# A change to a kernel

A Trainium2 kernel in raw Bass. Each change is traced through the code before it is run; then its result is given, and at the end why.

## The inputs

From the reference program:

~~~python
kernel_name = 'mk_decoder_postln_d2_seqx_r4_4818c7'
~~~

The reference program's inputs, by name, type and shape:

~~~text
x: float32 [32, 128, 256]
ctx_1024: float32 [32, 128, 256]
L0_attn_Wg: float32 [256, 256]
L0_attn_bg: float32 [256]
L0_attn_Wv: float32 [256, 256]
L0_attn_bv: float32 [256]
L0_attn_Wo: float32 [256, 256]
L0_attn_bo: float32 [256]
L0_xattn_Wq: float32 [256, 256]
L0_xattn_bq: float32 [256]
L0_xattn_Wk: float32 [256, 256]
L0_xattn_bk: float32 [256]
L0_xattn_Wv: float32 [256, 256]
L0_xattn_bv: float32 [256]
L0_xattn_Wo: float32 [256, 256]
L0_xattn_bo: float32 [256]
L0_ffn_w_int8: int32 [256, 256]
L0_ffn_weight_scale: float32 []
L0_ffn_bias: float32 [256]
L1_attn_ln_w: float32 [256]
L1_attn_ln_b: float32 [256]
L1_attn_v_w: float32 [512, 256]
L1_attn_v_b: float32 [512]
L1_attn_mx_w: float32 [1152, 256]
L1_attn_mx_b: float32 [1152]
L1_attn_h_w: float32 [256, 512]
L1_attn_h_b: float32 [256]
L1_attn_qk_gamma: float32 [2, 128]
L1_attn_qk_beta: float32 [2, 128]
L1_attn_ema_delta: float32 [256, 16, 1]
L1_attn_ema_alpha: float32 [256, 16, 1]
L1_attn_ema_beta: float32 [256, 16, 1]
L1_attn_ema_gamma: float32 [256, 16]
L1_attn_ema_omega: float32 [256]
L1_attn_rb_alpha: float32 [1, 128]
L1_attn_rb_beta: float32 [1, 128]
L1_xattn_Wq: float32 [1024, 256]
L1_xattn_bq: float32 [1024]
L1_xattn_Wk: float32 [1024, 256]
L1_xattn_bk: float32 [1024]
L1_xattn_Wv: float32 [1024, 256]
L1_xattn_bv: float32 [1024]
L1_xattn_Wo: float32 [256, 1024]
L1_xattn_bo: float32 [256]
L1_ffn_router_w: float32 [8, 256]
L1_ffn_w1: float32 [8, 256, 1024]
L1_ffn_w2: float32 [8, 1024, 256]
~~~

## The kernel

This version passes the check below. Parts that the changes do not touch are left out, as marked.

~~~python
import math
from contextlib import ExitStack
import numpy as np
import concourse.bass as bass
from concourse import mybir
F32 = mybir.dt.float32
BF16 = mybir.dt.bfloat16
I32 = mybir.dt.int32
U32 = mybir.dt.uint32
ALU = mybir.AluOpType
ACT = mybir.ActivationFunctionType
AX = mybir.AxisListType
P = 128
B, S, D = 32, 128, 256
TILES = B * S // P
# ... lines 16 to 78 left out
    G, W = 4, 64
# ... lines 80 to 132 left out
class NormRoots:
# ... lines 134 to 158 left out
    def roots(self, act, first, last):
        act.wait_ge(self.inverted, last)
        at = slice(self.CHUNK * first, self.CHUNK * last)
        act.activation(self.rn[:, at, :], self.rn[:, at, :], ACT.Sqrt).then_inc(self.rooted, last - first)
# ... lines 163 to 168 left out
def l0_attn_project(nc, xt_in, xt, wgv, bgv, ema, gamma, omega, gv, norms, ident, identb, lpad, rpad, kp):
    NP = TILES // 2
    FIRSTS = [0, 1, 2, 4, 8, 12, 16, 20, 24, 28]
    with ExitStack() as stack:
# ... lines 173 to 197 left out
        with nc.Block() as block:
# ... lines 199 to 229 left out
            def _(act):
# ... lines 231 to 238 left out
                def exponentials():
                    act.wait_ge(arg_done, 1)
                    act.activation(ex[:, :, :, :], arg[:, :, :, :], ACT.Exp).then_inc(exp_done, 1)
                sigmoids()
                logarithms()
                exponentials()
                norms.roots(act, 0, norms.NC - 1)
# ... lines 246 to 305 left out
def l0_attn_heads(nc, x_in, xt, wgv, bgv, bvc, gv, norms, ident, lpad, rpad, kp, wo, bo, toep, ah, x_out, xs, xo, zero, zeroed):
    G = 4
# ... lines 308 to 310 left out
    with ExitStack() as stack:
# ... lines 312 to 350 left out
        def walk(steps):
            for s in range(-2, TILES + 8):
                for lag, g in steps:
                    if 0 <= s - lag < TILES:
                        g(s - lag)
# ... lines 356 to 359 left out
        with nc.Block() as block:
            @block.gpsimd
            def _(pool):
# ... lines 363 to 391 left out
                def bias_x(n):
# ... lines 393 to 397 left out
                def roots(g):
                    item_done(pool, mv_done, g, G)
                    slot_free(pool, normed, g, 2, G)
                    pool.tensor_tensor(lnm[:, g % 2, 2, :], mv[:, g % 2, :, 1], eps[:, :], ALU.add).then_inc(ln_step, 1)
                    pool.wait_ge(ln_step, 3 * g + 1)
                    pool.tensor_tensor(lnm[:, g % 2, 0, :], lnm[:, g % 2, 2, :], half[:, :], ALU.pow).then_inc(ln_step, 1)
                    pool.wait_ge(ln_step, 3 * g + 2)
                    pool.tensor_tensor(lnm[:, g % 2, 3, :], mv[:, g % 2, :, 0], lnm[:, g % 2, 0, :], ALU.mult).then_inc(ln_step, 1)
                    pool.wait_ge(ln_step, 3 * g + 3)
                    pool.tensor_tensor(lnm[:, g % 2, 1, :], lnm[:, g % 2, 3, :], neg[:, :], ALU.mult).then_inc(ln_done, 1)
                walk([(1, weigh_odd), (-2, pads), (0, lambda n: mask_c(n, 1)), (1, lambda n: mask_e(n, 0)), (1, lambda n: mask_e(n, 1)),
                      (2, bias_x), (3, last_of_group(roots)), (-1, lambda n: mask_c(n, 0))])
# ... lines 410 to 448 left out
            def _(dve):
# ... lines 450 to 496 left out
                def residual(n):
# ... lines 498 to 509 left out
                walk([(1, weigh_even), (0, lambda n: fold_bias() if n == 0 else None), (0, lambda n: correlate(n, 1)), (2, divide), (0, row_sums), (2, residual), (-1, lambda n: correlate(n, 0)), (0, fitness)])
            @block.tensor
            def _(pe):
# ... lines 513 to 519 left out
                def project_v(n):
# ... lines 521 to 542 left out
                def score(n, u):
# ... lines 544 to 560 left out
                def transpose_e(n, j):
                    i = 4 * n + j
                    item_done(pe, masked, 2 * n + j // 2)
                    if j == 0:
                        slot_free(pe, divided, n, 1)
                    elif j == 1 and n == 0:
                        pe.wait_ge(bo_done, 1)
                    elif j == 1:
                        slot_free(pe, residual_done, n, 1)
                    else:
                        pe.wait_ge(et_copied, i - 1)
                    for h in range(4):
                        last = pe.transpose(ps_e[j % 2][:, h, :], e[:, n % 2, j // 2, 4 * (j % 2) + h, :], ident[:, :])
                    last.then_inc(e_transposed, 1)
                def apply(n):
# ... lines 576 to 593 left out
                def multiply(n):
# ... lines 595 to 602 left out
                walk([(3, multiply), (2, lambda n: transpose_e(n, 0)), (0, project_v), (2, lambda n: transpose_e(n, 1)), (1, sum_inverse), (2, lambda n: transpose_e(n, 2)), (2, lambda n: transpose_e(n, 3)), (0, lambda n: score(n, 1)), (2, apply), (-1, transposes), (-1, lambda n: score(n, 0))])
            @block.scalar
            def _(act):
                norms.logarithms(act, LAST, norms.NC)
                norms.roots(act, LAST, norms.NC)
# ... lines 608 to 627 left out
                def exponentials(n, u):
                    i = 2 * n + u
                    item_done(act, weighted1 if u else weighted0, n)
                    slot_free(act, e_transposed, i, 4, 2)
                    act.activation(e[:, n % 2, u, :, :], wt[:, u, :, :], ACT.Exp).then_inc(exped, 1)
                def copy_et(n):
                    slot_free(act, applied, n, 1)
                    for j in range(4):
                        item_done(act, e_transposed, 4 * n + j)
                        act.activation(et[:, j // 2, 4 * (j % 2):4 * (j % 2) + 4, :], ps_e[j % 2][:, :, :], ACT.Copy).then_inc(et_copied, 1)
                def normalise(n):
# ... lines 639 to 643 left out
                walk([(8, normalise), (2, lambda n: exponentials(n, 1)), (0, lambda n: guard(n, 0)), (2, copy_et), (0, copy_v), (0, lambda n: guard(n, 1)), (1, lambda n: exponentials(n, 0)), (-1, copy_ops)])
        kit.clear_semaphores()
def l0_xattn(nc, x_in, ctx4, bv, bo, ah, kv, x_out):
    G = 4
    NG, GP, PAIRS = TILES // G, G * P, H // 2
    with ExitStack() as stack:
# ... lines 650 to 684 left out
                 "scored", "maxed", "shifted", "exped", "summed", "inverted", "e_scaled", "e_transposed", "et_copied", "applied",
                 "ot_copied", "multiplied", "x_biased", "residual_done", "stats_done", "mv_done", "ln_step", "ln_done", "normed")
        (band_set, band_cut, band_ready, biases_loaded, va_zeroed, set_,
         bkp_done, xt_ready, xt_copied, q_projected, k_projected, v_projected, q_biased, k_biased, v_biased,
         scored, maxed, shifted, exped, summed, inverted, e_scaled, e_transposed, et_copied, applied,
         ot_copied, multiplied, x_biased, residual_done, stats_done, mv_done, ln_step, ln_done, normed) = (kit.sem(n) for n in names)
        x_loaded = [kit.sem(f"x_loaded{b}") for b in range(3)]
        c_loaded = [kit.sem(f"c_loaded{b}") for b in range(2)]
        stored = [kit.sem(f"stored{u}") for u in range(2)]
        def rows(a, g):
            return a[G * g:G * g + G, :, :].rearrange("t p d -> p t d")
        def x_group(g):
            return x[:, g % 3, :, :] if g else ah.l0_x
        def ctx_group(g):
            return cxt[:, g % 2, :, :] if g else ah.l0_cxt
        def x_ready(eng, g):
            if g:
                item_done(eng, x_loaded[g % 3], (g - 1) // 3, 16)
            else:
                eng.wait_ge(ah.l0_x_loaded, 16)
        def ctx_ready(eng, g):
            if g:
                item_done(eng, c_loaded[g % 2], (g - 1) // 2, 16)
            else:
                eng.wait_ge(ah.l0_cx_loaded, 16)
        def walk(steps):
            for s in range(-G, TILES + 8):
                for lag, count, f in steps:
                    if 0 <= s - lag < count:
                        f(s - lag)
        def at_part(i, f):
            return (i - G, TILES, lambda n: f(n // G) if n % G == 0 else None)
        with nc.Block() as block:
            @block.gpsimd
            def _(pool):
                pool.memset(band[:, :, :], 0.0).then_inc(band_set, 1)
                pool.memset(swap[:, :, :, :], 0.0).then_inc(band_set, 1)
                pool.wait_ge(band_set, 2)
                pool.affine_select(out=band[:, :, :], in_=band[:, :, :], compare_op=ALU.is_ge, fill=-1e30, base=64,
                                   pattern=[[0, 4], [-1, P]], channel_multiplier=1).then_inc(band_cut, 1)
                pool.wait_ge(band_cut, 1)
                pool.affine_select(out=band[:, :, :], in_=band[:, :, :], compare_op=ALU.is_ge, fill=-1e30, base=64,
                                   pattern=[[0, 4], [1, P]], channel_multiplier=-1).then_inc(band_cut, 1)
                pool.affine_select(out=swap[:, 0, :, :], in_=swap[:, 0, :, :], compare_op=ALU.is_ge, fill=-1e30, base=0,
                                   pattern=[[0, 4], [1, P]], channel_multiplier=-1).then_inc(band_cut, 1)
                pool.affine_select(out=swap[:, 1, :, :], in_=swap[:, 1, :, :], compare_op=ALU.is_ge, fill=-1e30, base=0,
                                   pattern=[[0, 4], [-1, P]], channel_multiplier=1).then_inc(band_cut, 1)
                pool.memset(half[:, :], -0.5).then_inc(set_, 1)
                pool.memset(neg[:, :], -1.0).then_inc(set_, 1)
                pool.memset(eps[:, :], LN_EPS).then_inc(set_, 1)
                pool.wait_ge(set_, 3)
                pool.wait_ge(biases_loaded, 2 * 16)
                def bias_x(g):
                    x_ready(pool, g)
                    slot_free(pool, residual_done, g, 2, G)
                    pool.tensor_tensor(xb[:, g % 2, :, :], x_group(g), b_o[:, :].unsqueeze(1).to_broadcast([P, G, D]),
                                       ALU.add).then_inc(x_biased, 1)
                def scale_e(n):
                    for u in range(2):
                        item_done(pool, inverted, 2 * n + u)
                        pool.tensor_tensor(e[:, n % 2, u, :, :], e[:, n % 2, u, :, :], spread(ri[:, n % 2, u, :], P),
                                           ALU.mult).then_inc(e_scaled, 1)
                count = [0]
                def roots(g):
                    item_done(pool, mv_done, g, G)
                    slot_free(pool, normed, g, 2, G)
                    pool.tensor_tensor(ln[:, g % 2, 2, :], mv[:, g % 2, :, 1], eps[:, :], ALU.add).then_inc(ln_step, 1)
                    pool.wait_ge(ln_step, 3 * g + 1)
                    pool.tensor_tensor(ln[:, g % 2, 0, :], ln[:, g % 2, 2, :], half[:, :], ALU.pow).then_inc(ln_step, 1)
                    pool.wait_ge(ln_step, 3 * g + 2)
# ... lines 755 to 761 stand in the diff
                    slot_free(sp, x_biased, g, 3)
                    slot_free(sp, xt_ready, g, 3, 2)
                    sp.dma_start(x[:, g % 3, :, :], rows(x_in, g)).then_inc(x_loaded[g % 3], 16)
                    slot_free(sp, v_projected, g, 2, 2)
                    sp.dma_start(cxt[:, g % 2, :, :], ctx4[g, :, :].rearrange("p (k n) -> p k n", k=2)).then_inc(c_loaded[g % 2], 16)
                def store(g):
                    item_done(sp, normed, g, G)
                    sp.dma_start(rows(x_out, g), y[:, g % 2, :, :]).then_inc(stored[g % 2], 16)
                load(1)
                for dst, src in ((b_v[:, :], bcast(bv)), (b_o[:, :], bcast(bo))):
                    sp.dma_start(dst, src).then_inc(biases_loaded, 16)
                load(2)
                for g in range(NG):
                    if g + 3 < NG:
                        load(g + 3)
                    if g + 3 == NG:
                        kv.load_weights(sp)
                        for early in range(2):
                            kv.load_ctx(sp, early)
                    if g >= 1:
                        store(g - 1)
                store(NG - 1)
                for u in range(2):
                    sp.wait_ge(stored[u], 16 * NG // 2)
            @block.tensor
            def _(pe):
                def transposes(g):
                    x_ready(pe, g)
                    for i in range(2):
                        slot_free(pe, v_biased, 2 * g + i, 2, 2)
                        for t in range(G):
                            last = pe.transpose(ps_p[i][:, t * P:(t + 1) * P], x_group(g)[:, t, i * P:(i + 1) * P], ident[:, :])
                        last.then_inc(xt_ready, 1)
                def project_q(g):
                    if g == 0:
                        pe.wait_ge(ah.l0_loaded, ah.L0_LOADS)
                    pe.wait_ge(xt_copied, 2 * g + 2)
                    for c in range(2):
                        for k in range(2):
                            last = pe.matmul(ps_p[c][:, :], w_q[:, k, c * P:(c + 1) * P], xt[:, k, :], start=k == 0, stop=k == 1)
                        last.then_inc(q_projected, 1)
                def project_k(g):
                    ctx_ready(pe, g)
                    for c in range(2):
                        item_done(pe, q_biased, 2 * g + c)
                        for k in range(2):
                            last = pe.matmul(ps_p[c][:, :], w_k[:, k, c * P:(c + 1) * P], ctx_group(g)[:, k, :], start=k == 0, stop=k == 1)
                        last.then_inc(k_projected, 1)
                def project_v(g):
                    for i in range(2):
                        item_done(pe, k_biased, 2 * g + i, 2)
                        for t in range(2):
                            for k in range(2):
                                last = pe.matmul(ps_p[i][:, t * D:(t + 1) * D], ctx_group(g)[:, k, (2 * i + t) * P:(2 * i + t + 1) * P],
                                                 w_v[:, k, :], start=k == 0, stop=k == 1)
                        last.then_inc(v_projected, 1)
                def score(n):
                    g, t = n // G, n % G
                    if n == 0:
                        pe.wait_ge(band_ready, 2)
                    item_done(pe, k_biased, g, 4)
                    slot_free(pe, shifted, 2 * n + 1, 2)
                    for c in range(2):
                        for quarter in range(4):
                            u, q = quarter // 2, quarter % 2
                            at = slice(32 * quarter, 32 * quarter + 32)
                            pe.matmul(ps_s[u][:, q, 2 * c:2 * c + 2, :], qt[at, g % 2, c, t * P:(t + 1) * P],
                                      kt[at, g % 2, c, :, t * P:(t + 1) * P], start=c == 0, stop=False)
                    for u in range(2):
                        for q in range(2):
                            for lo in range(2):
                                rows64, keys64 = slice(64 * lo, 64 * lo + 64), slice(64 - 64 * lo, 128 - 64 * lo)
                                held = slice(64 * (lo ^ q), 64 * (lo ^ q) + 64)
                                last = pe.matmul(ps_s[u][rows64, q, :, keys64], identb[held, held], (swapb if q else bandb)[held, :, keys64],
                                                 start=False, stop=True)
                        last.then_inc(scored, 1)
                def transpose_e(n, parts):
                    for j in parts:
                        item_done(pe, e_scaled, 2 * n + j // 2)
                        if j == 0:
                            slot_free(pe, ot_copied, n, 1)
                        elif j == 1:
                            slot_free(pe, residual_done, n, 2)
                        else:
                            pe.wait_ge(et_copied, 4 * n + j - 1)
                        for i in range(4):
                            last = pe.transpose(ps_e[j % 2][:, i, :], e[:, n % 2, j // 2, 4 * (j % 2) + i, :], ident[:, :])
                        last.then_inc(e_transposed, 1)
                def apply(n):
                    item_done(pe, et_copied, n, 4)
                    item_done(pe, v_biased, n // G, G)
                    for c in range(2):
                        for odd in range(2):
                            for j in range(4):
                                last = pe.matmul(ps_e[0][32 * j:32 * j + 32, c, :],
                                                 va[:, n // G % 2, n % G, 4 * c + j, odd:odd + 2, :].rearrange("p a d -> p (a d)"),
                                                 et[:, j, 2 * c + odd, :], start=odd == 0, stop=odd == 1)
                    last.then_inc(applied, 1)
                def multiply(n):
                    item_done(pe, ot_copied, n)
                    if n + 1 < TILES:
                        pe.wait_ge(et_copied, 4 * (n + 1) + 4)
                    else:
                        slot_free(pe, residual_done, n, 1)
                    for c in range(2):
                        last = pe.matmul(ps_e[1][:, 0:2, :].rearrange("p a b -> p (a b)"), ot[:, n % 2, c, :], w_o[:, c, :],
                                         start=c == 0, stop=c == 1)
                    last.then_inc(multiplied, 1)
                def early(n):
# ... lines 871 to 878 stand in the diff
                act.wait_ge(band_cut, 4)
                act.activation(swapb[0:64, :, :], swap[0:64, 0, :, :], ACT.Copy)
                act.activation(swapb[64:128, :, :], swap[64:128, 1, :, :], ACT.Copy).then_inc(band_ready, 1)
                act.activation(bandb[:, :, :], band[:, :, :], ACT.Copy).then_inc(band_ready, 1)
                def copy_xt(g):
                    slot_free(act, q_projected, g, 1, 2)
                    for i in range(2):
                        item_done(act, xt_ready, 2 * g + i)
                        act.activation(xt[:, i, :], ps_p[i][:, :], ACT.Copy).then_inc(xt_copied, 1)
                def bias_q(g):
                    slot_free(act, scored, g, 2, 2 * G)
                    for c in range(2):
                        item_done(act, q_projected, 2 * g + c)
                        act.activation(qt[:, g % 2, c, :], ps_p[c][:, :], ACT.Identity, bias=b_q[:, c:c + 1]).then_inc(q_biased, 1)
                def bias_k(g):
                    if g == 0:
                        act.wait_ge(bkp_done, 1)
                    for c in range(2):
                        item_done(act, k_projected, 2 * g + c)
                        for odd in range(2):
                            act.activation(kt[:, g % 2, c, odd, :], ps_p[c][:, :], ACT.Identity, bias=b_kp[:, odd, c:c + 1],
                                           scale=par[:, odd:odd + 1]).then_inc(k_biased, 1)
                def exponentials(n, u):
                    slot_free(act, e_transposed, n, 2, 4)
                    item_done(act, shifted, 2 * n + u)
                    act.activation(e[:, n % 2, u, :, :], sx[:, u, :, :], ACT.Exp, scale=HD ** -0.5).then_inc(exped, 1)
                def copy_et(n, parts):
                    slot_free(act, applied, n, 1)
                    for j in parts:
                        item_done(act, e_transposed, 4 * n + j)
                        act.activation(et[:, j, :, :], ps_e[j % 2][:, :, :], ACT.Copy).then_inc(et_copied, 1)
                def copy_ot(n):
                    item_done(act, applied, n)
                    slot_free(act, multiplied, n, 2)
                    act.activation(ot[:, n % 2, :, :], ps_e[0][:, 0:2, :], ACT.Copy).then_inc(ot_copied, 1)
                def normalise(n):
                    g, t = n // G, n % G
                    item_done(act, ln_done, g)
# ... lines 917 to 924 stand in the diff
            def _(dve):
                dve.memset(va[:, :, :, :, 1, :], 0.0).then_inc(va_zeroed, 1)
                dve.wait_ge(ah.l0_loaded, ah.L0_LOADS)
                for odd in range(2):
                    ins = dve.tensor_scalar(b_kp[:, odd, :], b_k[:, :], par[:, odd:odd + 1], None, ALU.mult)
                ins.then_inc(bkp_done, 1)
                def shift(n, u):
                    i = 2 * n + u
                    item_done(dve, scored, i)
                    scores = ps_s[u][:, :, :, :].rearrange("p q h k -> p (q h) k")
                    slot_free(dve, shifted, i, 2)
                    dve.tensor_reduce(top[:, u, :], scores, AX.X, ALU.max).then_inc(maxed, 1)
                    item_done(dve, maxed, i)
                    slot_free(dve, exped, i, 2)
                    dve.tensor_tensor(sx[:, u, :, :], scores, spread(top[:, u, :], P), ALU.subtract).then_inc(shifted, 1)
                def sums(n, u):
                    i = 2 * n + u
                    item_done(dve, exped, i)
                    slot_free(dve, inverted, i, 4)
                    dve.tensor_reduce(rs[:, n % 2, u, :], e[:, n % 2, u, :, :], AX.X, ALU.add).then_inc(summed, 1)
                    item_done(dve, summed, i)
                    slot_free(dve, e_scaled, i, 4)
                    dve.reciprocal(ri[:, n % 2, u, :], rs[:, n % 2, u, :]).then_inc(inverted, 1)
                def bias_v(g):
                    slot_free(dve, applied, g, 2, G)
                    if g == 0:
                        dve.wait_ge(biases_loaded, 2 * 16)
                    for t in range(G):
                        item_done(dve, v_projected, 2 * g + t // 2)
                        dve.tensor_tensor(va[:, g % 2, t, :, 0:3:2, :],
                                          ps_p[t // 2][:, t % 2 * D:t % 2 * D + D].rearrange("p (j a d) -> p j a d", a=2, d=HD),
                                          b_v[:, :].rearrange("p (j a d) -> p j a d", a=2, d=HD), ALU.add).then_inc(v_biased, 1)
                def residual(n):
                    g, t = n // G, n % G
                    item_done(dve, multiplied, n)
                    item_done(dve, x_biased, g)
                    slot_free(dve, normed, n, 2 * G)
                    dve.tensor_tensor(r[:, g % 2, t, :], ps_e[1][:, 0:2, :].rearrange("p a b -> p (a b)"), xb[:, g % 2, t, :],
                                      ALU.add).then_inc(residual_done, 1)
                    item_done(dve, residual_done, n)
                    slot_free(dve, mv_done, n, 2)
                    dve.bn_stats(stats[:, n % 2, :], r[:, g % 2, t, :]).then_inc(stats_done, 1)
# ... lines 967 to 973 stand in the diff
    G, CH = 4, D // 4
    def __init__(self, nc, stack, toep):
        kit = Kit(nc, stack, "cv")
        self.kit, self.toep = kit, toep
        self.t = kit.sb("t", [P, self.CH, P])
        self.xg = kit.sb("xg", [P, BM, self.CH])
        self.t_zeroed, self.t_loaded, self.x_loaded = kit.sem("t_zeroed"), kit.sem("t_loaded"), kit.sem("x_loaded")
    def clear(self, pool):
        pool.memset(self.t[:, :, :], 0.0).then_inc(self.t_zeroed, 1)
    def load_blocks(self, sp, g):
        if g == 0:
            sp.wait_ge(self.t_zeroed, 1)
        sp.dma_start(self.t[L * g:L * g + L, :, L * g:L * g + L],
                     self.toep[:, self.CH * g:self.CH * g + self.CH, :]).then_inc(self.t_loaded, 16)
    def load_x(self, sp, xn):
        for g in range(self.G):
            sp.dma_start(self.xg[L * g:L * g + L, :, :], xn[:, :, self.CH * g:self.CH * g + self.CH]).then_inc(self.x_loaded, 16)
class GatedAttentionInput:
    G = 4
    def __init__(self, nc, stack, m):
        kit = Kit(nc, stack, "mw")
        self.m, self.kit = m, kit
        self.w_v, self.w_r, self.w_uh = (kit.sb(n, [P, 2, HV]) for n in ("w_v", "w_r", "w_uh"))
        self.w_z = kit.sb("w_z", [P, 2, Z])
        self.w_h = kit.sb("w_h", [P, 4, D])
        self.b_v, self.b_uh = kit.sb("b_v", [P, HV]), kit.sb("b_uh", [P, HV])
        self.b_h = kit.sb("b_h", [P, D])
        self.b_r = kit.sb("b_r", [P, 4])
        self.zp = kit.sb("zp", [P, 5])
        self.rot = kit.sb("rot", [P, 2, L])
        self.ab = kit.sb("ab", [P, 2, 2])
        self.same = kit.sb("same", [P, P])
        self.xin = kit.sb("xin", [P, 2, 2, self.G, D])
        self.w_loaded = kit.sem("w_loaded")
        self.xin_loaded = [[kit.sem(f"{c}_loaded{u}") for u in range(2)] for c in ("xn", "mx")]
    def load_weights(self, sp):
        m = self.m
        loads = [(self.w_z, m["wz"]), (self.w_v, m["wv"]), (self.w_r, m["wr"]), (self.w_uh, m["wuh"]), (self.w_h, m["wh"])]
        for dst, src in loads:
            sp.dma_start(dst[:, :, :], src.rearrange("(k p) n -> p k n", p=P)).then_inc(self.w_loaded, 16)
        for dst, src in ((self.b_v, m["bv"]), (self.b_uh, m["buh"]), (self.b_h, m["bh"])):
            sp.dma_start(dst[:, :], bcast(src)).then_inc(self.w_loaded, 16)
        sp.dma_start(self.zp[:, :], m["zp"]).then_inc(self.w_loaded, 16)
        sp.dma_start(self.b_r[:, :], m["br"]).then_inc(self.w_loaded, 16)
        sp.dma_start(self.rot[:, :, :], m["rot"]).then_inc(self.w_loaded, 16)
        sp.dma_start(self.ab[:, :, :], m["ab"]).then_inc(self.w_loaded, 16)
        sp.dma_start(self.same[:, :], m["same"]).then_inc(self.w_loaded, 16)
    W_LOADS = 16 * 13
    def load(self, sp, c, src, g):
        tiles = src.rearrange("l (t b) d -> t l b d", b=BQ)
        for t in range(self.G):
            sp.dma_start(self.xin[:, g % 2, c, t, :], tiles[self.G * g + t, :, :, :]).then_inc(self.xin_loaded[c][g % 2], 16)
class EarlyKeysValues:
    G, W = 2, 64
    NG, GP, C = TILES // G, G * P, H * W // P
    STEPS = 8
    COUNT = STEPS * NG
    def __init__(self, nc, stack, ctx, w, k_out, v_out):
        kit = Kit(nc, stack, "kv")
        self.ctx, self.w, self.k_out, self.v_out = ctx, w, k_out, v_out
        self.w_kv = kit.sb("w_kv", [P, 2, 2, H * self.W])
        self.w_k, self.w_v = self.w_kv[:, 0, :, :], self.w_kv[:, 1, :, :]
        self.b_k = kit.sb("b_k", [P, self.C])
        self.room = kit.sb("room", [P, 2, self.G, D])
        self.ct = kit.sb("ct", [P, 2, 2, self.GP])
        self.kt = kit.sb("kt", [P, 2, self.C, self.GP])
        self.va = kit.sb("va", [P, 2, self.G, H * self.W])
        self.k_loaded, self.v_loaded = kit.sem("k_loaded"), kit.sem("v_loaded")
        self.c_loaded = [kit.sem(f"c_loaded{b}") for b in range(2)]
        self.made, self.kept = kit.sem("made"), kit.sem("kept")
        self.k_stored = [kit.sem(f"k_stored{b}") for b in range(2)]
# ... lines 1045 to 1123 left out
def l0_ffn(nc, x_in, w_int, w_scale, bias_row, ln_w, ln_b, ah, kv, cv, x_out, xn_out):
    magic = 1.5 * 2.0 ** 23
    G = 4
    NG = TILES // G
    with ExitStack() as stack:
# ... lines 1129 to 1170 left out
        with nc.Block() as block:
# ... lines 1172 to 1206 left out
            def _(pool):
# ... lines 1208 to 1216 left out
                def bias_x(g):
# ... lines 1218 to 1225 left out
                def roots(g):
                    item_done(pool, mv_done, g, G)
                    slot_free(pool, normed, g, 2, G)
                    slot_free(pool, renormed, g, 2, G)
                    mean, var = mv[:, g % 2, :, 0], mv[:, g % 2, :, 1]
                    at = [ln[:, g % 2, i, :] for i in range(8)]
                    then(pool.tensor_tensor(at[2], var, eps[:, :], ALU.add))
                    then(pool.tensor_tensor(at[0], at[2], half[:, :], ALU.pow))
                    pool.tensor_tensor(at[3], mean, at[0], ALU.mult).then_inc(ln_step, 1)
                    pool.tensor_tensor(at[4], var, at[0], ALU.mult).then_inc(ln_step, 1)
                    count[0] += 2
                    pool.wait_ge(ln_step, count[0])
                    pool.tensor_tensor(at[1], at[3], neg[:, :], ALU.mult).then_inc(ln_done, 1)
                    then(pool.tensor_tensor(at[5], at[4], at[0], ALU.mult))
                    then(pool.tensor_tensor(at[6], at[5], eps[:, :], ALU.add))
                    then(pool.tensor_tensor(at[2], at[6], half[:, :], ALU.pow))
                    pool.tensor_tensor(at[7], at[2], at[0], ALU.mult).then_inc(ln_done, 1)
# ... lines 1243 to 1250 left out
                for s in range(NG + 2):
                    if s < NG:
                        bias_x(s)
# ... lines 1254 to 1257 left out
                    if 0 <= s - 1 < NG:
                        roots(s - 1)
            @block.scalar
            def _(act):
# ... lines 1262 to 1271 left out
                def apply(g):
# ... lines 1273 to 1284 left out
                for s in range(1, NG + 2):
# ... lines 1286 to 1291 left out
                    if 0 <= s - 2 < NG:
                        apply(s - 2)
# ... lines 1294 to 1297 left out
            def _(pe):
# ... lines 1299 to 1305 left out
                def multiply(g):
# ... lines 1307 to 1315 left out
                for s in range(NG):
# ... lines 1317 to 1319 left out
                    multiply(s)
# ... lines 1321 to 1323 left out
            def _(dve):
# ... lines 1325 to 1351 left out
                def residual(g):
# ... lines 1353 to 1379 left out
                for s in range(NG + 2):
                    if s < NG:
                        quantise(s)
                    if 0 <= s - 1 < NG:
                        residual(s - 1)
# ... lines 1385 to 1390 left out
    G, CH = cv.G, cv.CH
# ... lines 1392 to 1433 left out
def mega_attn(nc, x_in, xn_in, mx_in, ah, kv, cv, mw, x_out):
    G = 4
    NG, GP = TILES // G, G * P
    XT = 3
    with ExitStack() as stack:
# ... lines 1439 to 1493 left out
        def walk(steps):
            for n in range(-1, NG + 3):
                for lag, f in steps:
                    if 0 <= n - lag < NG:
                        f(n - lag)
        def tiles(a):
            return a.rearrange("l (t b) d -> t l b d", b=BQ)
        with nc.Block() as block:
# ... lines 1502 to 1554 left out
            def _(act):
                def copy_xt(g, side):
# ... lines 1557 to 1580 left out
                def copy_et(g):
                    item_done(act, e_transposed, g)
                    slot_free(act, attended, g, 1, G)
                    act.activation(et[:, :, :], ps_s[:, :, :], ACT.Copy).then_inc(et_copied, 1)
# ... lines 1585 to 1588 left out
                walk([(-1, lambda g: copy_xt(g, 0)), (0, lambda g: silu_v(g, 0)), (0, exponential), (0, lambda g: tanh_u(g, 0)), (0, lambda g: silu_v(g, 1)), (0, lambda g: silu_r(g, 0)), (-1, lambda g: copy_xt(g, 1)), (0, copy_et), (1, lambda g: silu_h(g, 0)), (0, lambda g: silu_r(g, 1)), (1, lambda g: silu_h(g, 1)), (-1, silu_z), (0, lambda g: tanh_u(g, 1))])
# ... lines 1590 to 1592 left out
            def _(dve):
# ... lines 1594 to 1620 left out
                def bias_v(g, side):
# ... lines 1622 to 1627 left out
                def shift(g):
                    item_done(dve, scored, g)
                    dve.tensor_tensor(s[:, :, :], ps_s[:, :, :], bm[:, :].unsqueeze(1).to_broadcast([P, G, P]), ALU.add).then_inc(s_biased, 1)
                    item_done(dve, s_biased, g)
                    dve.tensor_reduce(st[:, 0, :], s[:, :, :], AX.X, ALU.max).then_inc(maxed, 1)
                    item_done(dve, maxed, g)
                    slot_free(dve, exped, g, 1)
                    dve.tensor_tensor(sx[:, :, :], s[:, :, :], over_keys(st[:, 0, :]), ALU.subtract).then_inc(shifted, 1)
                def scale_e(g):
# ... lines 1637 to 1687 left out
                def apply(g, side):
# ... lines 1689 to 1693 left out
                walk([(0, lambda g: bias_u(g, 0)), (0, scale_z), (0, lambda g: bias_v(g, 0)), (0, lambda g: bias_u(g, 1)), (0, shift), (0, lambda g: bias_v(g, 1)), (1, lambda g: bias_h(g, 0)), (0, scale_e), (0, lambda g: gate(g, 0)), (2, lambda g: apply(g, 0)), (0, lambda g: gate(g, 1)), (2, lambda g: apply(g, 1)), (1, lambda g: mix(g, 0)), (1, lambda g: sum_mix(g, 0)), (1, lambda g: bias_h(g, 1)), (1, lambda g: moments(g, 0)), (1, lambda g: mix(g, 1)), (1, lambda g: sum_mix(g, 1)), (1, lambda g: moments(g, 1))])
            @block.tensor
            def _(pe):
# ... lines 1697 to 1718 left out
                def project_v(g, side):
# ... lines 1720 to 1729 left out
                def score(g):
# ... lines 1731 to 1756 left out
                def transpose_e(g):
                    item_done(pe, e_scaled, g)
                    for t in range(G):
                        last = pe.transpose(ps_s[:, t, :], en[:, t, :], ident[:, :])
                    last.then_inc(e_transposed, 1)
# ... lines 1762 to 1788 left out
                walk([(0, lambda g: project_u(g, 0)), (0, project_z), (0, lambda g: project_v(g, 0)), (-1, lambda g: transposes(g, 0)), (0, lambda g: project_u(g, 1)), (0, score), (0, lambda g: project_v(g, 1)), (1, lambda g: project_h(g, 0)), (-1, lambda g: transposes(g, 1)), (0, lambda g: project_r(g, 0)), (0, transpose_e), (0, lambda g: project_r(g, 1)), (0, lambda g: attend(g, 0)), (0, lambda g: attend(g, 1)), (1, lambda g: project_h(g, 1))])
# ... lines 1790 to 1794 left out
def l1_xattn(nc, x_in, k_in, v_in, ah, router, w12, xs, xs_zeroed, w_first, xg, w_loaded, xg_loaded, expert, place, split, extra, xo, xo_stored):
    G, W = 2, 64
    NG, GP, C = TILES // G, G * P, H * W // P
    with ExitStack() as stack:
# ... lines 1799 to 1864 left out
        def walk(even, odd):
            for s in range(-G, TILES + 8):
                for lag, f in odd if s % G else even:
                    n = s - lag
                    if lag < 0:
                        if n % G == s % G and n // G < NG:
                            f(n // G)
                    elif 0 <= n < TILES:
                        f(n)
        def part(f, *which):
            return [(-G, lambda g, i=i: f(g, i)) for i in which]
        with nc.Block() as block:
            @block.gpsimd
            def _(pool):
# ... lines 1879 to 1902 left out
                def bias_x(g):
# ... lines 1904 to 1907 left out
                def scale_e(n, u):
# ... lines 1909 to 1911 left out
                def roots(g):
                    item_done(pool, mv_done, g, G)
                    slot_free(pool, doubled, g, 2, G)
                    pool.tensor_tensor(ln[:, g % 2, 2, :], mv[:, g % 2, :, 1], eps[:, :], ALU.add).then_inc(ln_step, 1)
                    pool.wait_ge(ln_step, 3 * g + 1)
                    pool.tensor_tensor(ln[:, g % 2, 0, :], ln[:, g % 2, 2, :], half[:, :], ALU.pow).then_inc(ln_step, 1)
                    pool.wait_ge(ln_step, 3 * g + 2)
                    pool.tensor_tensor(ln[:, g % 2, 3, :], mv[:, g % 2, :, 0], ln[:, g % 2, 0, :], ALU.mult).then_inc(ln_step, 1)
                    pool.wait_ge(ln_step, 3 * g + 3)
                    pool.tensor_tensor(ln[:, g % 2, 1, :], ln[:, g % 2, 3, :], neg[:, :], ALU.mult).then_inc(ln_done, 1)
# ... lines 1922 to 1936 left out
                walk([(0, lambda n: bias_x(n // G)), (0, lambda n: scale_e(n, 0)), (0, lambda n: scale_e(n, 1)), (6, dispatch)],
                     [(0, lambda n: scale_e(n, 0)), (0, lambda n: scale_e(n, 1)), (3, lambda n: roots(n // G)), (3, lambda n: number_rows(n // G)), (6, dispatch)])
# ... lines 1939 to 1972 left out
            def _(pe):
# ... lines 1974 to 1981 left out
                def project_q(g, i):
# ... lines 1983 to 2000 left out
                def score(n, u):
# ... lines 2002 to 2011 left out
                def transpose_e(n, j):
                    item_done(pe, e_scaled, 2 * n + j // 2)
                    slot_free(pe, et_copied, 4 * n + j, 2)
                    for i in range(4):
                        last = pe.transpose(ps_e[j % 2][:, i, :], e[:, n % 2, j // 2, 4 * (j % 2) + i, :], ident[:, :])
                    last.then_inc(e_transposed, 1)
                def apply(n, u):
# ... lines 2019 to 2029 left out
                def multiply(n):
# ... lines 2031 to 2063 left out
                walk([(0, lambda n: score(n, 0)), (2, multiply), (-G, transposes), (6, lambda n: count(n // G)), (0, lambda n: score(n, 1)), (1, lambda n: transpose_e(n, 2)), (1, lambda n: transpose_e(n, 3))] +
                     part(project_q, 0) +
                     [(1, lambda n: apply(n, 0)), (0, lambda n: transpose_e(n, 0)), (0, lambda n: transpose_e(n, 1))] +
                     part(project_q, 1) + [(1, lambda n: apply(n, 1)), (4, lambda n: transpose_y(n // G))],
                     [(0, lambda n: score(n, 0)), (5, lambda n: route(n // G)), (2, multiply), (1, lambda n: transpose_e(n, 2)), (1, lambda n: transpose_e(n, 3)), (0, lambda n: score(n, 1))] +
                     part(project_q, 2) +
                     [(1, lambda n: apply(n, 0)), (0, lambda n: transpose_e(n, 0)), (0, lambda n: transpose_e(n, 1))] +
                     part(project_q, 3) + [(1, lambda n: apply(n, 1))])
            @block.scalar
            def _(act):
# ... lines 2074 to 2077 left out
                def bias_q(g, i):
# ... lines 2079 to 2084 left out
                def exponentials(n, u):
                    slot_free(act, e_transposed, 2 * n + u, 4, 2)
                    item_done(act, shifted, 2 * n + u)
                    act.activation(e[:, n % 2, u, :, :], sx[:, u, :, :], ACT.Exp, scale=W ** -0.5).then_inc(exped, 1)
                def copy_et(n, j):
                    slot_free(act, applied, 2 * n + j // 2, 2)
                    item_done(act, e_transposed, 4 * n + j)
                    act.activation(et[:, j, :, :], ps_e[j % 2][:, :, :], ACT.Copy).then_inc(et_copied, 1)
                def copy_ot(n, u):
# ... lines 2094 to 2096 left out
                def normalise(g):
# ... lines 2098 to 2114 left out
                walk([(2, lambda n: copy_ot(n, 1)), (0, lambda n: exponentials(n, 0)), (-G, copy_xct), (1, lambda n: copy_et(n, 2)), (1, lambda n: copy_et(n, 3)), (4, lambda n: normalise(n // G)), (6, lambda n: gate_exp(n // G)), (0, lambda n: exponentials(n, 1)), (1, lambda n: copy_ot(n, 0))] +
                     part(bias_q, 0) + [(0, lambda n: copy_et(n, 0))] + part(bias_q, 1) +
                     [(0, lambda n: copy_et(n, 1)), (4, lambda n: copy_xr(n // G))],
                     [(2, lambda n: copy_ot(n, 1)), (0, lambda n: exponentials(n, 0)), (1, lambda n: copy_et(n, 2)), (1, lambda n: copy_et(n, 3))] +
                     part(bias_q, 2) +
                     [(1, lambda n: copy_ot(n, 0)), (0, lambda n: copy_et(n, 0)), (0, lambda n: exponentials(n, 1)), (0, lambda n: copy_et(n, 1))] +
                     part(bias_q, 3))
            @block.vector
            def _(dve):
                dve.memset(base[:, :, 0, :], 0.0)
                def shift(n, u):
                    i = 2 * n + u
                    item_done(dve, scored, i)
                    scores = ps_s[:, :, :, :].rearrange("p q c k -> p (q c) k")
                    slot_free(dve, shifted, i, 2)
                    dve.tensor_reduce(top[:, u, :], scores, AX.X, ALU.max).then_inc(maxed, 1)
                    item_done(dve, maxed, i)
                    slot_free(dve, exped, i, 2)
                    dve.tensor_tensor(sx[:, u, :, :], scores, spread(top[:, u, :], P), ALU.subtract).then_inc(shifted, 1)
# ... lines 2134 to 2141 left out
                def residual(n):
# ... lines 2143 to 2241 left out
                walk([(0, lambda n: shift(n, 0)), (2, residual), (0, lambda n: sums(n, 0)), (0, lambda n: shift(n, 1)), (6, lambda n: place_rows(n // G)), (0, lambda n: sums(n, 1))],
                     [(0, lambda n: shift(n, 0)), (0, lambda n: sums(n, 0)), (2, residual), (0, lambda n: shift(n, 1)), (5, lambda n: take_logits(n // G)), (5, lambda n: pick_expert(n // G, 0)), (0, lambda n: sums(n, 1)), (5, lambda n: pick_expert(n // G, 1))])
# ... lines 2244 to 2247 left out
def moe_experts(nc, ah, w12, w_first, xg, w_first_loaded, xg_first_loaded, expert, place, split, extra, xs, xo, xo_stored, x_out):
# ... lines 2249 to 2251 left out
    with ExitStack() as stack:
# ... lines 2253 to 2274 left out
        shift = kit.sb("shift", [P, TILES])
# ... lines 2276 to 2298 left out
        with nc.Block() as block:
# ... lines 2300 to 2390 left out
            def _(act):
# ... lines 2392 to 2403 left out
                def apply(b):
                    item_done(act, shift_done, b)
                    for t in range(YB):
                        at = slice(YB * b + t, YB * b + t + 1)
                        act.activation(acc[:, YB * b + t, :], r[:, b, t, :], ACT.Identity, scale=rstd[:, at], bias=shift[:, at]).then_inc(normed, 1)
                unrolled(NB, [(0, root), (0, apply)])
            @block.vector
            def _(dve):
                def copy_xt(j):
# ... lines 2413 to 2460 left out
                unrolled(GROUPS, [(0, copy_xt), (2, rows_of), (2, gate_y), (3, lambda j: map_singles() if j == 0 else None)])
# ... lines 2462 to 2466 left out
                def invert(b):
# ... lines 2468 to 2471 left out
                    dve.scalar_tensor_tensor(out=shift[:, at], in0=mv[:, at, 0], scalar=-1.0, in1=rstd[:, at],
# ... lines 2473 to 2580 left out
~~~

## The check

Each version is built for the chip and then run in the instruction-level simulator with its race detector on. The run must end, and the outputs must be finite and agree with the reference within bounds. A version can fail by a data race, a semaphore race, a deadlock, NaN or inf, wrong values, a read of memory that it has not written, or a refusal by the build. The simulator fills memory that was never written with NaN and refuses most reads of bytes that still belong to an earlier tile.

## Change 1, to the kernel above

~~~diff
--- before.py
+++ after.py
@@ -755,7 +755,7 @@
                     pool.tensor_tensor(ln[:, g % 2, 3, :], mv[:, g % 2, :, 0], ln[:, g % 2, 0, :], ALU.mult).then_inc(ln_step, 1)
                     pool.wait_ge(ln_step, 3 * g + 3)
                     pool.tensor_tensor(ln[:, g % 2, 1, :], ln[:, g % 2, 3, :], neg[:, :], ALU.mult).then_inc(ln_done, 1)
-                walk([(0, TILES, scale_e), at_part(4, bias_x), (G + 2, TILES, lambda n: roots(n // G) if n % G == 0 else None)])
+                walk([(0, TILES, scale_e), at_part(5, bias_x), (G + 3, TILES, lambda n: roots(n // G) if n % G == 0 else None)])
             @block.sync
             def _(sp):
                 def load(g):
@@ -871,8 +871,8 @@
                     if n == 0:
                         pe.wait_ge(v_biased, TILES)
                     kv.make(pe, n, n + 1)
-                walk([(1, TILES, lambda n: transpose_e(n, (0, 1))), at_part(0, transposes), at_part(1, project_q), at_part(2, project_k),
-                      at_part(3, project_v), (1, TILES, lambda n: transpose_e(n, (2, 3))), (0, TILES, score), (1, TILES, apply), (2, TILES, multiply),
+                walk([(2, TILES, lambda n: transpose_e(n, (0, 1))), at_part(0, transposes), at_part(1, project_q), at_part(2, project_k),
+                      at_part(3, project_v), (2, TILES, lambda n: transpose_e(n, (2, 3))), (0, TILES, score), (2, TILES, apply), (3, TILES, multiply),
                       (TILES + 1, L0X_LAST, early)])
             @block.scalar
             def _(act):
@@ -917,8 +917,8 @@
                     slot_free(act, stored[g % 2], g // 2, 1, 16)
                     act.activation(y[:, g % 2, t, :], r[:, g % 2, t, :], ACT.Identity, scale=ln[:, g % 2, 0, t:t + 1],
                                    bias=ln[:, g % 2, 1, t:t + 1]).then_inc(normed, 1)
-                walk([(1, TILES, lambda n: copy_et(n, (0, 1))), at_part(0, copy_xt), at_part(1, bias_q), at_part(2, bias_k),
-                      (1, TILES, lambda n: exponentials(n, 1)), (1, TILES, lambda n: copy_et(n, (2, 3))), (7, TILES, normalise), (1, TILES, copy_ot),
+                walk([(2, TILES, lambda n: copy_et(n, (0, 1))), (8, TILES, normalise), (1, TILES, lambda n: exponentials(n, 1)),
+                      (2, TILES, lambda n: copy_et(n, (2, 3))), (2, TILES, copy_ot), at_part(0, copy_xt), at_part(1, bias_q), at_part(2, bias_k),
                       (0, TILES, lambda n: exponentials(n, 0)), (TILES + 1, 2, lambda n: kv.keep(act, n, n + 1)),
                       (TILES + 5, L0X_LAST - 2, lambda n: kv.keep(act, n + 2, n + 3))])
             @block.vector
@@ -967,7 +967,7 @@
                     item_done(dve, stats_done, n)
                     slot_free(dve, ln_done, g, 2)
                     dve.bn_aggr(mv[:, g % 2, t, :], stats[:, n % 2, :]).then_inc(mv_done, 1)
-                walk([at_part(3, bias_v), (0, TILES, lambda n: shift(n, 0)), (2, TILES, residual), (0, TILES, lambda n: shift(n, 1)),
+                walk([at_part(3, bias_v), (0, TILES, lambda n: shift(n, 0)), (3, TILES, residual), (0, TILES, lambda n: shift(n, 1)),
                       (0, TILES, lambda n: sums(n, 0)), (0, TILES, lambda n: sums(n, 1))])
         kit.clear_semaphores()
 class ConvolutionInput:
~~~

### Trace

1. The diff, in order.
- Pool walk: `bias_x` goes from part 4 to 5 (`xb`, `x_biased`), and `roots` from lag G+2 to G+3, i.e. 7 (`ln`, `mv`, `ln_step`, `ln_done`).
- PE walk: `transpose_e` and `apply` go from lag 1 to 2, `multiply` from 2 to 3 (`e`, `et`, `ps_e`, `e_transposed`, `applied`, `multiplied`).
- ACT walk: both `copy_et` entries and `copy_ot` go from lag 1 to 2. `normalise` goes from lag 7 to 8 and moves ahead of `exponentials(n, 1)`. The xt, q and k parts move later.
- DVE walk: `residual` goes from lag 2 to 3 (`r`, `stats`, `mv`).

2. Helper meaning and order. The bodies of `item_done` and `slot_free` are left out. The uses fix them: `item_done(sem, i)` waits for i+1 increments (times the per-item count), and `slot_free(sem, i, bufs)` waits for i-bufs+1. `walk` runs s from -4 to 39 and emits each entry with n = s - lag. The Trainium skill states that the ScalarE, VectorE and GpSimd queues are strict FIFO, so a wait early in a step holds everything after it.

3. `e` slots under the longer lag. Does `exponentials(n, 0)` still find its slot? It waits `slot_free(act, e_transposed, n, 2, 4)`, which is 4(n-1). For n=4 that is 12, the transposes of tiles 0 to 2. PE emits tile 2's transposes at step 4, ahead of `score(4)`, while ACT emits `copy_et(2, ...)` at step 4 ahead of `exponentials(4, 0)`. The two-slot ring therefore still turns over here.

4. `ps_e` banks. Can `multiply` overwrite a transpose? At PE step s, `multiply(s-3)` waits `et_copied` of 4(s-2)+4, so tile s-2 has been copied out. The following `transpose_e(s-1, ...)` with j=1 waits `residual_done` of s-2, met by `residual(s-3)` on DVE at step s. The distance between `transpose_e` and `multiply` is one step, as it was, and `residual` moved with them. This closes on those waits.

5. `ps_p` parts on ACT. At step 0 the PE entries run T01, transposes, q, k, v; the part lags put these at steps -4, -3, -2 and -1 for group 0. ACT's copies for them fall in the same steps, now after `copy_et`, `exponentials(n, 1)` and `copy_ot`. In step 4, for example, group 2's transposes precede PE's T23 of tile 2, and `copy_et(2, (2, 3))` on ACT precedes `copy_xt(2)`. T23 follows `transposes(2)` on PE, which waits only `v_biased` of group 1, done by DVE at step 3. No loop shows there.

6. `normalise` against its producer. The chain starts with `item_done(act, ln_done, g)`. For g=0, n=0 this is emitted at ACT step 8 and needs `ln_done` >= 1. Only `roots` increments `ln_done`. `roots(0)` is emitted at pool step 7, after `scale_e(7)`, because `(0, TILES, scale_e)` stands first in that walk.

7. What does `scale_e(7)` need? For u=1, `item_done(pool, inverted, 2 * n + u)` is index 15, so `inverted` >= 16. That increment comes from `sums(7, 1)`, at DVE step 7, which waits `item_done(dve, exped, 15)`, i.e. `exped` >= 16.

8. Who makes the sixteenth `exped`? `exponentials(n, 0)` at lag 0 gives eight increments for tiles 0 to 7 by ACT step 7. `exponentials(n, 1)` at lag 1 gives seven for tiles 0 to 6 by the same step. That totals 15. The sixteenth is `exponentials(7, 1)`, at ACT step 8. The new ACT list reads `copy_et(n, (0, 1))`, then `normalise`, then `exponentials(n, 1)`, so it stands behind `normalise(0)`.

9. Does anything break the ring? ACT `normalise(0)` waits on `roots(0)`, which sits behind pool's `scale_e(7)`, which waits on DVE's `sums(7, 1)`, which waits on ACT's `exponentials(7, 1)`, queued behind `normalise(0)`. All three queues are in order. The other input of `roots(0)`, `mv_done` 4, comes from `residual(3)` at DVE step 6 and does not help. In the old order `roots(0)` stood behind `scale_e(6)`, and `exponentials(6, 1)` preceded `normalise(0)` within ACT step 7, so that ring was open.

10. Remaining places: `bias_x(g)` at part 5 is emitted at step 4g+1 and `residual(4g)` runs at 4g+3, so the later load of `xb` still precedes its use. `load` merely follows `x_biased`.

11. Weighing: the waits on buffers and banks examined hold, while the ring in step 9 is closed by program order and semaphore counts on every schedule, at the first group. The forecast is that ACT, GpSimd and VectorE stop around step 8 of this block and the run never ends.

Verdict before the run: it deadlocks (chance of passing: 2 in 100).

### Result

The version deadlocked.

~~~text
DeadlockException: Deadlock detected!
simulate(): machine quiescent with 15 timeline(s) still parked — deadlock:
  Core 0: ACT waits for PL, PL waits for DVE, DVE waits for ACT.
  Core 0: ACT is stuck at I-10183 (Activation, kernel.py:918): l0x_ln_done (Sem241) is 0 and must be >= 1. PL I-7445 (TensorTensor, kernel.py:757) would add 1, but comes 4 instructions after I-7437, where PL is s
~~~

## Trying a fix

Step 9 found this ring. `Sem241`, at 0 where 1 is wanted, is the `ln_done` that `normalise(0)` awaits. PL `I-7445` at line 757 is its increment in `roots(0)`, queued behind `scale_e(7)`. ACT must issue `exponentials(7, 1)` before `normalise(0)`.

~~~diff
--- before.py
+++ after.py
@@ -918,5 +918,5 @@
                     act.activation(y[:, g % 2, t, :], r[:, g % 2, t, :], ACT.Identity, scale=ln[:, g % 2, 0, t:t + 1],
                                    bias=ln[:, g % 2, 1, t:t + 1]).then_inc(normed, 1)
-                walk([(2, TILES, lambda n: copy_et(n, (0, 1))), (8, TILES, normalise), (1, TILES, lambda n: exponentials(n, 1)),
+                walk([(2, TILES, lambda n: copy_et(n, (0, 1))), (1, TILES, lambda n: exponentials(n, 1)), (8, TILES, normalise),
                       (2, TILES, lambda n: copy_et(n, (2, 3))), (2, TILES, copy_ot), at_part(0, copy_xt), at_part(1, bias_q), at_part(2, bias_k),
                       (0, TILES, lambda n: exponentials(n, 0)), (TILES + 1, 2, lambda n: kv.keep(act, n, n + 1)),
~~~

At ACT step 8 `exponentials(7, 1)` now brings `exped` to 16 before `normalise(0)` waits, so `sums(7, 1)`, `scale_e(7)` and `roots(0)` can run; later groups repeat this. All the new lags stay, and `normalise(31)` falls on step 39, the last one walked. The remaining risk is the tail, where `early(0)` now precedes `multiply(31)` and `kv.make` is left out. It probably uses other banks. Chance of passing: 87 in 100.

The patched version passed the check.

The pass bears out the cause and the order of `exponentials(n, 1)` and `normalise`; the patched version was not run on a chip. The patch cures the ring and keeps every new lag, giving up only that `normalise` goes ahead of `exponentials(n, 1)`. It still goes ahead of `copy_et(n, (2, 3))`. "ACT must issue" holds only while Pool's list keeps `scale_e` ahead of `roots`: with `roots` first, `roots(0)` would no longer stand behind `scale_e(7)`, and this ring would be open too. "It probably uses other banks" guessed at the left-out `kv.make`. The run gives no sign of a clash there, without showing which banks it uses.

## Why change 1 failed

A step number orders entries only within one queue; across engines only the semaphores do. On an in-order queue, an entry that waits must stand behind every entry of its own queue that its producer needs. The rule comes from the code's waits and the strict FIFO that the Trainium skill states for these engines. Before the change, lag G + 2 put `roots(0)` behind `scale_e(6)`, whose `exponentials(6, 1)` stood ahead of `normalise(0)` in ACT step 7. The skill's hang page lists unsatisfiable waits as a hang cause, so a chip would hang too (not run).

The trace in hindsight. The forecast was right. Steps 6 to 9 decided it, counting 15 `exped` increments before `normalise(0)` against the 16 needed.

Step 5 is false in "waits only `v_biased` of group 1": `transposes` also calls `x_ready(pe, g)`. It is also false in "At step 0 the PE entries run T01, transposes, q, k, v": that is their list order, and of these only `transposes(1)` falls in step 0. The v part has no copy on ACT either, since `bias_v` on DVE takes it.

Step 10 is false in "the later load of `xb`": `xb` is written by `bias_x` on Pool, while `load` fills `x` and `cxt`. It is also false in "`load` merely follows `x_biased`": it also waits on `xt_ready` and `v_projected`.

Step 2 inferred the left-out bodies of `item_done` and `slot_free`. The message's "must be >= 1" fits that reading for `ln_done`. The pass of the patched version, which keeps all the new lags, shows that they do not deadlock in the simulator.

To carry over. When lags or the order of entries change in per-engine step lists, count the increments emitted ahead of each moved wait on its in-order queue, and follow the producer's own predecessors on its queue back to the waiting engine.
